# A change to a kernel

A Trainium2 kernel in raw Bass. Each change is traced through the code before it is run; then its result is given, and at the end why.

## The kernel

This version passes the check below. Parts that the changes do not touch are left out, as marked.

~~~python
from contextlib import ExitStack
import numpy as np
import concourse.bass as bass
from concourse import mybir
F32 = mybir.dt.float32
F16 = mybir.dt.float16
BF16 = mybir.dt.bfloat16
I32 = mybir.dt.int32
ACT = mybir.ActivationFunctionType
ALU = mybir.AluOpType
AX = mybir.AxisListType
P = 128
B, N, D = 8, 1024, 64
NT = N // P
HEADS, HID = 8, 128
E = 64
HALF = 512
NEG = -1.0e30
LOWEST = -3.0e38
SPLIT = 4096.0
# ... lines 21 to 23 left out
FREE = 1
class Mem:
    def __init__(self, nc, ctx, tag=""):
        self.nc, self.ctx, self.tag, self.sems = nc, ctx, tag, []
    def sb(self, name, shape, dt=F32):
        return self.ctx.enter_context(self.nc.sbuf_tensor(self.tag + name, shape, dt))
    def ps(self, name, shape, dt=F32):
        return self.ctx.enter_context(self.nc.psum_tensor(self.tag + name, shape, dt))
    def sem(self, name):
        if not self.sems:
            self.ctx.callback(self.clear)
        self.sems.append(self.nc.alloc_semaphore(self.tag + name))
        return self.sems[-1]
# ... lines 37 to 39 left out
def cols(i, width=P):
    return slice(i * width, (i + 1) * width)
def apart(eng, c):
    eng.sem_inc(c["passed"], 1)
def make_constants(nc, c):
    with ExitStack() as ctx:
        m = Mem(nc, ctx)
        zeroed = m.sem("ident_zeroed")
# ... lines 48 to 50 left out
            def _(pool):
                pool.memset(c["ident"][:, :], 0.0).then_inc(zeroed, 1)
                pool.wait_ge(zeroed, 1)
                pool.affine_select(out=c["ident"][:, :], in_=c["ident"][:, :], compare_op=ALU.not_equal, fill=1.0,
                                   base=0, pattern=[[-1, P]], channel_multiplier=1).then_inc(built, 1)
                pool.wait_ge(built, 1)
                pool.tensor_copy(c["ident16"][:, :], c["ident"][:, :]).then_inc(built, 1)
                pool.wait_ge(built, 2)
# ... lines 59 to 63 left out
            def _(sp):
                for dst, src in pairs:
                    sp.dma_start(dst, src).then_inc(loaded, 16)
                sp.wait_ge(loaded, 16 * len(pairs))
def layer_norm(nc, X, tag, pairs=(), out=None):
    CH = 4
    with ExitStack() as ctx:
# ... lines 71 to 77 left out
        S = {k: m.sem("ln_" + k + tag) for k in ("sum", "mean", "centred", "centred_pool", "squared", "square_sum",
                                                 "var", "std", "rstd", "done", "done_pool", "stored")}
# ... lines 80 to 86 left out
        DVE, POOL = slice(0, GD), slice(GD, G)
        with nc.Block() as block:
# ... lines 89 to 103 left out
            def _(dve):
# ... lines 105 to 123 left out
                def scale(k):
# ... lines 125 to 138 left out
            def _(pool):
# ... lines 140 to 143 left out
                def scale(k):
# ... lines 145 to 154 left out
            def _(act):
                for k in range(CH + 1):
                    if k < CH:
                        act.wait_ge(S["centred"], k + 1)
                        act.wait_ge(S["centred_pool"], k + 1)
                        act.activation(sq[:, k, :, :], rows(k, slice(0, G)), ACT.Square).then_inc(S["squared"], 1)
                    if k:
                        act.wait_ge(S["var"], k)
                        act.activation(std[:, k - 1, :], var[:, k - 1, :], ACT.Sqrt).then_inc(S["std"], 1)
def l0_prepare(nc, w, X, st):
    LANES = 2
    with ExitStack() as ctx:
        m = Mem(nc, ctx)
        W2 = m.sb("W2", [D, 2 * D])
        WT2 = m.sb("WT2", [D, 2 * D])
        wvec = m.sb("wvec", [D, 3])
        ones = m.sb("ones0", [P, P])
# ... lines 172 to 193 left out
        def each_lane(eng, steps, ahead=()):
            def pair(b, last=False):
# ... lines 196 to 209 left out
        S = {k: m.sem("l0_" + k) for k in (
            "projected", "projected_n", "projected_c", "projected_g", "ht_copied", "slope", "lrelu", "h_copied", "masked", "nmax", "alpha_exp", "alpha_inv", "alpha", "alphaT_ps",
            "alphaT", "agg_ps", "agg", "agg_exp", "agg_relu", "he", "edge_ps", "q", "Tse", "beta_t", "beta32",
            "beta_hi", "beta", "se_ps", "c_lg", "c_max", "c_sub", "c_exp", "c_sum", "c_inv", "c_ready",
            "cT_ps", "batch")}
        c_stored = [m.sem(f"l0_c_stored{l}") for l in range(LANES)]
        with nc.Block() as block:
# ... lines 217 to 239 left out
            def _(dve):
# ... lines 241 to 275 left out
                def agg(b, l):
# ... lines 277 to 279 left out
                    pairs = psN_[l][:, HALF:HALF + E].rearrange("p (j i) -> p j i", i=2)
# ... lines 281 to 300 left out
                def coef_logits(b, l):
# ... lines 302 to 309 left out
                    dve.tensor_tensor(out=alT_[l][:, :, :], in0=alT_[l][:, :, :],
                                      in1=cst_[l][:, 0, :].unsqueeze(2).broadcast_to([P, NT, E]),
                                      op=ALU.subtract).then_inc(S["c_sub"], 1)
                def coef_scale(b, l):
# ... lines 314 to 317 left out
                    dve.reciprocal(cst_[l][:, 1, :], cst_[l][:, 0, :]).then_inc(S["c_inv"], 1)
# ... lines 319 to 324 left out
            def _(act):
                act.sem_inc(S["beta_t"], LANES)
                act.sem_inc(S["batch"], LANES)
                for l in range(LANES):
                    act.sem_inc(c_stored[l], 16)
                def slope(b, l):
                    act.wait_ge(S["projected_n"], b + 1)
                    act.activation(lg_[l][:, :], psN_[l][:, :], ACT.Copy, scale=0.2).then_inc(S["slope"], 1)
# ... lines 333 to 351 left out
                def edge_tanh(b, l):
                    act.wait_ge(S["edge_ps"], b + 1)
                    act.activation(small_[l][:, 4:5], psN_[l][:, 0:1], ACT.Copy, scale=0.5).then_inc(S["q"], 1)
# ... lines 355 to 364 left out
                def copy_coefs(b, l):
                    act.wait_ge(S["cT_ps"], b + 1)
                    act.wait_ge(c_stored[l], 8 * (b - l) + 16)
                    act.activation(cT_[l][:, :], psN_[l][0:E, :], ACT.Copy).then_inc(S["batch"], 1)
# ... lines 369 to 371 left out
            def _(pe):
                pe.sem_inc(S["projected_g"], LANES)
                ident = st["ident"]
# ... lines 375 to 404 left out
                def alpha(b, l):
                    pe.wait_ge(S["alpha"], b + 1)
                    apart(pe, st)
                    for t in range(NT):
                        last = pe.transpose(psN_[l][:, cols(t, E)], al_[l][0:E, cols(t)], ident[0:E, 0:E])
# ... lines 410 to 424 left out
                def coefs(b, l):
                    pe.wait_ge(S["c_ready"], b + 1)
                    apart(pe, st)
                    for t in range(NT):
                        last = pe.transpose(psN_[l][0:E, cols(t)], alT_[l][:, t, :], ident[:, :])
                    last.then_inc(S["cT_ps"], 1)
                each_lane(pe, [project_nodes, project_gate, alpha, agg, edge, edge_score, project_ht, project_h, coefs],
                          ahead=(project_ht, project_h))
def l0_industry(nc, w, st, adjT, IND):
    PARTS = 4
    with ExitStack() as ctx:
        m = Mem(nc, ctx)
        xT = m.sb("xTi", [D, B, N])
# ... lines 438 to 443 stand in the diff
        psI = [m.ps(f"psI{i}", [P, B, D]) for i in range(2)]
        w_loaded, x_loaded = m.sem("ind_w_loaded"), [m.sem(f"ind_x_loaded{k}") for k in range(PARTS)]
        adj_loaded = [m.sem("adjrow_loaded0"), m.sem("adjrow_loaded1")]
# ... lines 447 to 452 stand in the diff
                sp.dma_start(Wi[:, :], w["Wind"]).then_inc(w_loaded, 16)
                for k in range(PARTS):
                    sp.dma_start(xT[:, cols(k, B // PARTS), :], w["xT"][:, cols(k, B // PARTS), :])\
                        .then_inc(x_loaded[k], 16)
                sp.dma_start(adjT[:, :, :], w["adjT"]).then_inc(adjT_loaded, 16)
                for t in range(NT):
# ... lines 459 to 464 stand in the diff
                    dve.wait_ge(adj_loaded[t % 2], 16 * (t // 2 + 1))
                    dve.tensor_scalar(out=st["neg"][:, t, :], in0=adj[:, t % 2, :], scalar1=0.0, scalar2=NEG,
                                      op0=ALU.is_equal, op1=ALU.mult).then_inc(deg_part, 1)
                    dve.tensor_reduce(out=deg[:, t:t + 1], in_=adj[:, t % 2, :], axis=AX.X, op=ALU.add)\
                        .then_inc(deg_part, 1)
                dve.wait_ge(deg_part, 2 * NT)
# ... lines 471 to 473 left out
                dve.reciprocal(rdeg[:, :], deg[:, :]).then_inc(deg_ready, 1)
            @block.tensor
            def _(pe):
# ... lines 477 to 485 left out
                pe.wait_ge(adjT_loaded, 16)
                pe.wait_ge(y_ready, B)
                for t in range(NT):
                    if t >= 2:
                        pe.wait_ge(ind_ready, t - 1)
                    for j in range(NT):
                        last = pe.matmul(psI[t % 2][:, :, :], adjT[:, j, cols(t)], Y[:, j, :, :],
# ... lines 493 to 495 left out
            def _(act):
                for b in range(B):
                    act.wait_ge(y_ps, b + 1)
                    act.activation(Y[:, :, b, :], psY[b % 2][:, :, :], ACT.Copy).then_inc(y_ready, 1)
                act.wait_ge(deg_ready, 1)
                for t in range(NT):
                    act.wait_ge(ind_ps, t + 1)
                    act.activation(IND[:, t, :, :], psI[t % 2][:, :, :], ACT.Copy, scale=rdeg[:, t:t + 1])\
                        .then_inc(ind_ready, 1)
def l0_edges(nc, st, gT, y):
# ... lines 506 to 508 left out
    with ExitStack() as ctx:
# ... lines 510 to 518 left out
        sel = m.sem("sel_step")
        c_loaded = [m.sem(f"edge_c_loaded{k}") for k in range(RING)]
        S = {k: m.sem("edge_" + k) for k in ("beta", "v", "relu", "exp", "elu", "y", "summed", "g")}
# ... lines 522 to 664 left out
def l0_combine(nc, w, st, X, IND, gT):
    LANES = 2
    with ExitStack() as ctx:
# ... lines 668 to 681 left out
        S = {k: m.sem("comb_" + k) for k in ("ind", "g", "tr", "indT", "fc1", "fc2", "tanh1", "tanh2", "t", "diff", "w", "w1",
                                             "gN", "d", "d2", "d3", "x")}
# ... lines 684 to 689 left out
        with nc.Block() as block:
            @block.sync
            def _(sp):
                sp.dma_start(X[:, :, :, :], w["x"]).then_inc(x_loaded, 16)
            @block.tensor
            def _(pe):
# ... lines 696 to 700 left out
                def turn(b, l):
                    pe.wait_ge(S["ind"], b + 1)
                    pe.wait_ge(S["g"], b + 1)
                    pe.wait_ge(S["tanh2"], b + 1)
                    apart(pe, st)
                    for t in range(NT):
                        pe.transpose(psF[l][0:D, cols(t)], indb[l][:, t, :], st["ident"][:, :])
                        last = pe.transpose(psGn[l][:, t, :], gb[l][:, cols(t)], st["ident"][0:D, 0:D])
                    last.then_inc(S["tr"], 1)
# ... lines 710 to 742 left out
            def _(dve):
# ... lines 744 to 748 left out
                def subtract(b, l):
# ... lines 750 to 769 left out
                def add_x(b, l):
                    dve.wait_ge(x_loaded, 16)
                    dve.wait_ge(S["d3"], b + 1)
                    dve.tensor_tensor(out=X[:, :, b, :], in0=X[:, :, b, :], in1=d[l][:, :, :], op=ALU.add)\
                        .then_inc(S["x"], 1)
                each_lane(dve, [stage_industry, copy_g, subtract, subtract_tanh, to_sigmoid, weigh, add_g, add_x])
def layer0(nc, w, c, X):
    with ExitStack() as ctx:
# ... lines 778 to 780 left out
        with ExitStack() as inner:
            mi = Mem(nc, inner)
            adjT = mi.sb("adjT0", [P, NT, N])
# ... lines 784 to 790 left out
        st["crows"] = nc.dram_tensor("coef_rows", [B * E, N], F32).ap()
# ... lines 792 to 796 left out
BIAS, SCALE_P, SCALE_N, WOUT = HID, HID + 1, HID + 2, HID + 3
WLIN = WOUT + D
SLOPE = 0.01
def l1_prepare(nc, w, c, X, st):
    with ExitStack() as ctx:
# ... lines 802 to 809 left out
        psC = m.ps("psC", [P, D])
        psX = [m.ps(f"psX{i}", [P, N], F16) for i in range(2)]
        S = {k: m.sem("l1p_" + k) for k in ("x_hi", "x_lo", "m_ps", "m_abs", "m_max", "pow2", "inv", "scale", "ms",
                                            "m_hi", "m_lo", "mask", "bb", "w_ps", "lin", "xt_ps", "xt_act", "xt_dve")}
# ... lines 814 to 863 left out
            def _(pool):
                pool.wait_ge(S["m_abs"], 2)
                pool.partition_all_reduce(top[:, 1, :], top[:, 0, :], P, bass.bass_isa.ReduceOp.max)\
                    .then_inc(S["m_max"], 1)
                pool.wait_ge(S["lin"], 1)
                pool.tensor_copy(st["H2"][:, :, :, :].rearrange("p t b f -> p (t b) f"),
                                 lin[:, :].unsqueeze(1).broadcast_to([P, NT * B, D])).then_inc(S["mask"], 1)
# ... lines 871 to 893 left out
            def _(act):
                act.wait_ge(S["m_ps"], 1)
                act.activation(Ms[:, :, :], psM[:, :, :], ACT.Abs).then_inc(S["m_abs"], 1)
                for b in range(B):
                    act.wait_ge(S["xt_ps"], b + 1)
                    act.activation(st["XT1"][D:P, b, :], psX[b % 2][0:D, :], ACT.Copy).then_inc(S["xt_act"], 1)
                    act.activation(st["XT1"][0:D, b, :], psX[b % 2][0:D, :], ACT.Copy).then_inc(S["xt_act"], 1)
def l1_heads(nc, c, st):
    U = B * HEADS
    RING = 4
    with ExitStack() as ctx:
# ... lines 905 to 930 left out
        S = {k: m.sem("l1_" + k) for k in (
            "scales", "weights", "g_ps", "g_hi", "g_lo", "gt_ps", "gt", "scores", "masked", "bias", "exps", "hi", "lo",
            "o_ps", "rinv32", "rinv_hi", "rinv", "r_ps", "r_copied", "o_scaled", "y_ps", "y", "h2_ps", "h2")}
# ... lines 934 to 947 left out
        with nc.Block() as block:
            @block.sync
            def _(sp):
                def turn(u, t, first=False):
# ... lines 952 to 967 left out
            def _(pool):
                def low(u, t, first=False):
                    g, half, r = NT * u + t, t // 4, t % 4
                    pool.wait_ge(S["hi"], g + 1)
                    if not first or half:
                        pool.wait_ge(lo_turned[r], 16 * (2 * u + half))
                    pool.tensor_tensor(out=Ln[:, r, :], in0=Z[:, r, :], in1=Hn[:, r, :], op=ALU.subtract)\
                        .then_inc(S["lo"], 1)
# ... lines 976 to 982 left out
                    pool.tensor_copy(TW[q][:, :], tab[:, u % HEADS, :]).then_inc(S["weights"], 1)
# ... lines 984 to 1097 left out
            def _(act):
# ... lines 1099 to 1103 left out
                def high(u, t, early=False):
                    g, half, r = NT * u + t, t // 4, t % 4
                    act.wait_ge(S["exps"], g + 1)
                    if not early:
                        act.wait_ge(S["lo"], g - 3)
                        act.wait_ge(hi_turned[r], 16 * (2 * u + half))
                    act.activation(Hn[:, r, :], Z[:, r, :], ACT.Copy).then_inc(S["hi"], 1)
                def g_high(u):
                    act.wait_ge(S["g_ps"], u + 1)
                    act.activation(gg[:, :, 0:D], psG[:, :].rearrange("p (t f) -> p t f", f=D), ACT.Copy,
                                   scale=1.0 / SPLIT).then_inc(S["g_hi"], 1)
                def relu(i, q, early=False):
                    act.wait_ge(S["y_ps"], i + 1)
                    if not early:
                        act.wait_ge(S["h2_ps"], i)
                    act.activation(yr[:, :], psY[:, :], ACT.Relu, bias=TW[q][:, BIAS:BIAS + 1], scale=1.0 - SLOPE)\
                        .then_inc(S["y"], 1)
# ... lines 1121 to 1144 left out
            def _(dve):
# ... lines 1146 to 1154 left out
                def bias(u, q, t):
# ... lines 1156 to 1186 left out
                def scale(i, early=False):
# ... lines 1188 to 1237 left out
def l1_output(nc, c, X, H2, bout):
    with ExitStack() as ctx:
        m = Mem(nc, ctx, "out_")
        neg, ident = c["neg"], c["ident"]
# ... lines 1242 to 1244 left out
        sc = m.sb("sc", [P, 4])
# ... lines 1246 to 1249 left out
            def _(act):
                h = H2[:, :, :, :].rearrange("p (k t) b f -> p k (t b f)", k=4)
                for k in range(4):
                    act.activation(Z[:, k, :], h[:, k, :], ACT.Abs).then_inc(absd, 1)
            @block.gpsimd
            def _(pool):
                pool.wait_ge(part_max, 5)
                pool.partition_all_reduce(top[:, 1:2], top[:, 0:1], P, bass.bass_isa.ReduceOp.max).then_inc(all_max, 1)
# ... lines 1258 to 1296 left out
        psE = [m.ps(f"psE{i}", [P, HALF]) for i in range(2)]
# ... lines 1298 to 1300 left out
        S = {k: m.sem(k) for k in (
            "h_hi", "h_lo", "xt_ps", "xt", "xg", "scores", "masked", "bias", "exps", "transposed", "hi", "lo",
            "o_ps", "ot", "on_ps", "rinv", "o1", "o2", "o3", "x")}
# ... lines 1304 to 1309 left out
        with nc.Block() as block:
            @block.gpsimd
            def _(pool):
                def add_x(i, b, half):
                    pool.wait_ge(S["o3"], i + 1)
                    dst = X[:, 4 * half:4 * half + 4, b, :]
                    pool.tensor_tensor(out=dst, in0=dst, in1=o3[:, :, :], op=ALU.add).then_inc(S["x"], 1)
# ... lines 1317 to 1325 left out
            def _(pe):
                def turn(b, q):
                    pe.wait_ge(S["h_lo"], b + 1)
                    for t in range(NT):
                        last = pe.transpose(psB16[:, cols(t)], HP[q][:, t, :], c["ident16"][:, :])
                    last.then_inc(S["xt_ps"], 1)
# ... lines 1332 to 1405 left out
            def _(act):
                def copy_turned(b, q):
                    act.wait_ge(S["xt_ps"], b + 1)
                    act.activation(XG[q][:, :], psB16, ACT.Copy).then_inc(S["xg"], 1)
                def exps(b, q, t):
                    act.wait_ge(S["bias"], NT * b + t + 1)
                    act.activation(Z[:, t % 4, :], Z[:, t % 4, :], ACT.Exp, bias=nb[:, t % 4:t % 4 + 1],
                                   scale=sc[:, 2:3], accum_out=rs[q][:, t:t + 1]).then_inc(S["exps"], 1)
                def high(b, t, first=False):
                    g = NT * b + t
                    half = t // 4
                    if t % 4 == 0 and not first:
                        act.wait_ge(S["o_ps"], 2 * b + half - 1)
                    for k in range(2):
                        act.wait_ge(S["transposed"], 2 * g + k + 1)
                        act.activation(EH[half][:, 4 * k:4 * k + 4, cols(t % 4)],
                                       psE[k][:, :].rearrange("p (j n) -> p j n", n=P), ACT.Copy).then_inc(S["hi"], 1)
                def copy_output(i, early=False):
# ... lines 1424 to 1426 left out
                    act.activation(OT[:, :], psA[:, :], ACT.Copy).then_inc(S["ot"], 1)
# ... lines 1428 to 1445 left out
            def _(dve):
                def split(b, q):
# ... lines 1448 to 1452 left out
                    dve.scalar_tensor_tensor(out=HP[q][:, :, D:2 * D], in0=h, scalar=sc[:, 0:1],
                                             in1=HP[q][:, :, 0:D], op0=ALU.mult, op1=ALU.subtract).then_inc(S["h_lo"], 1)
# ... lines 1455 to 1466 left out
                def bias(b, t):
                    dve.wait_ge(S["masked"], NT * b + t + 1)
                    dve.tensor_scalar(out=nb[:, t % 4:t % 4 + 1], in0=mx[:, t % 4:t % 4 + 1], scalar1=sc[:, 3:4],
                                      scalar2=LN_PEAK, op0=ALU.mult, op1=ALU.add).then_inc(S["bias"], 1)
                def low(b, t, between=None):
                    g = NT * b + t
                    half = t // 4
                    for k in range(2):
                        if k and between:
                            bias(between[0], between[2])
                        dve.wait_ge(S["hi"], 2 * g + k + 1)
                        dve.tensor_tensor(out=EL[half][:, 4 * k:4 * k + 4, cols(t % 4)],
                                          in0=psE[k][:, :].rearrange("p (j n) -> p j n", n=P),
                                          in1=EH[half][:, 4 * k:4 * k + 4, cols(t % 4)],
                                          op=ALU.subtract).then_inc(S["lo"], 1)
                def normalise(i, q, half):
                    dve.wait_ge(S["exps"], 4 * i + 4)
                    dve.reciprocal(rinv[:, :], rs[q][:, 4 * half:4 * half + 4]).then_inc(S["rinv"], 1)
# ... lines 1485 to 1489 left out
                def finish(i):
# ... lines 1491 to 1495 left out
                    dve.wait_ge(S["x"], i + FREE)
# ... lines 1497 to 1523 left out
                for t in range(2):
                    mask(0, 0, t)
                    bias(0, t)
# ... lines 1527 to 1530 left out
def layer1_weights(m, w):
    o = {"WhT": m.sb("WhT", [P, HEADS, 2, D]), "bh": m.sb("bh", [P, HEADS]), "bout": m.sb("bout", [P, D]),
         "tab": m.sb("tab", [P, HEADS, TAB])}
    pairs = [(o["tab"][:, :, WOUT:WOUT + D], w["Wout"]), (o["bh"][:, :], w["bh"]),
             (o["bout"][:, :], w["bout"].partition_broadcast(P))]
    for k in range(2):
        pairs += [(o["WhT"][:, :, k, :], w["WhT"]), (o["tab"][k * D:k * D + D, :, 0:HID], w["Wh"])]
    return o, pairs
def layer1(nc, w, c, X):
    with ExitStack() as ctx:
        m = Mem(nc, ctx)
        H2 = m.sb("H2", [P, NT, B, D])
        with ExitStack() as inner:
            mi = Mem(nc, inner)
            st = dict(c, H2=H2, XT1=mi.sb("XT1", [P, B, N], F16), XT2=mi.sb("XT2", [P, B, N], F16),
                      XP=mi.sb("XP", [P, NT, B, 2 * D], F16), M12=mi.sb("M12", [P, HEADS, D], F16),
                      tab=w["l1"]["tab"])
            l1_prepare(nc, w, c, X, st)
# ... lines 1549 to 1665 stand in the diff
    R = D + 1
    with ExitStack() as ctx:
        m = Mem(nc, ctx, "add_")
        neg, ident = c["neg"], c["ident"]
        Xb = [m.sb(f"Xb{q}", [P, NT, D]) for q in range(2)]
        Tb = [m.sb(f"Tb{q}", [D, N]) for q in range(2)]
# ... lines 1672 to 1684 left out
        psS = [m.ps(f"psT{i}", [P, N]) for i in range(2)]
        psE = [m.ps(f"psU{i}", [P, HALF]) for i in range(2)]
        psA = m.ps("psO", [R, HALF])
        psV = m.ps("psV", [P, HALF])
        psN = psV[:, 0:4 * R].rearrange("p (t r) -> p t r", r=R)
        S = {k: m.sem("at_" + k) for k in (
            "ones", "t_ps", "t", "v_ps", "v", "e1_ps", "e1", "e2_ps", "masked", "na", "bias", "relu",
            "joined", "exps", "transposed", "ev0", "ev1", "o_ps", "ot", "on_ps", "rinv", "o1", "o2", "oexp", "o3", "x")}
        staged = [m.sem(f"at_staged{q}") for q in range(2)]
# ... lines 1694 to 1701 left out
        def later(b, q, t, ahead, last=False):
            t = t + ahead
            return (b, q, t) if t < NT else None if last else (b + 1, 1 - q, t - NT)
        with nc.Block() as block:
            @block.sync
            def _(sp):
                def stage(b, q):
                    sp.dma_start(Xb[q][:, :, :], X[:, :, bass.ds(b, 1), :].squeeze(2)).then_inc(staged[q], 16)
                def unit(b, q, first=False, ending=False, last=False):
                    if not ending:
                        sp.wait_ge(S["t_ps"], 2 * b + 2)
                        apart(sp, c)
                        stage(b + 2, q)
                stage(0, 0)
                stage(1, 1)
                phases(sp, unit)
            @block.gpsimd
            def _(pool):
                def join(b, q, t):
                    g = NT * b + t
                    pool.wait_ge(S["relu"], g + 1)
                    pool.tensor_tensor(out=Z[:, t, :], in0=Z[:, t, :], in1=up[:, t % 2, :], op=ALU.add)\
                        .then_inc(S["joined"], 1)
                def add_x(b):
                    pool.wait_ge(S["o3"], b + 1)
                    pool.tensor_tensor(out=X[:, :, b, :], in0=X[:, :, b, :], in1=o2[:, :, :], op=ALU.add)\
                        .then_inc(S["x"], 1)
# ... lines 1729 to 1735 left out
                pool.sem_inc(S["x"], FREE)
                for q in range(2):
                    pool.memset(Hb[q][:, :, D:R], 1.0).then_inc(S["ones"], 1)
# ... lines 1739 to 1743 left out
            def _(pe):
# ... lines 1745 to 1762 left out
                def prepare_v(b, q):
                    for t in range(NT):
                        last = pe.matmul(psV[:, cols(t, D)], Tb[q][:, cols(t)], W3T[:, :], start=True, stop=True)
                    last.then_inc(S["v_ps"], 1)
                def transpose(b, t, first=False):
                    g = NT * b + t
                    pe.wait_ge(S["exps"], g + 1)
                    for k in range(2):
                        if not (first and t == 0):
                            pe.wait_ge(S[f"ev{k}"], g)
                        for j in range(4):
                            end = pe.transpose(psE[k][:, cols(j)], Z[:, t, cols(4 * k + j)], ident[:, :])
                        end.then_inc(S["transposed"], 1)
# ... lines 1776 to 1789 left out
                def turn(i):
                    pe.wait_ge(S["ot"], i + 1)
                    for t in range(4):
                        last = pe.transpose(psN[:, t, :], OT[:, cols(t)], ident[0:R, 0:R])
                    last.then_inc(S["on_ps"], 1)
# ... lines 1795 to 1845 left out
            def _(act):
# ... lines 1847 to 1853 left out
                def rise(b, q, t, early=False):
# ... lines 1855 to 1858 left out
                    act.activation(up[:, t % 2, :], Z[:, t, :], ACT.Relu, bias=e1[q][:, t:t + 1],
                                   scale=(1.0 - SLOPE) / SLOPE).then_inc(S["relu"], 1)
# ... lines 1861 to 1895 left out
            def _(dve):
# ... lines 1897 to 1918 left out
                def bias(b, q, half, early=False):
# ... lines 1920 to 1922 left out
                    if not early:
                        dve.wait_ge(S["bias"], i)
                    apart(dve, c)
                    dve.scalar_tensor_tensor(out=na[:, :], in0=mx[:, r], scalar=-(1.0 - SLOPE) / SLOPE, in1=e1[q][:, r],
                                             op0=ALU.mult, op1=ALU.subtract).then_inc(S["na"], 1)
                    dve.wait_ge(S["na"], i + 1)
                    dve.scalar_tensor_tensor(out=nb[:, r], in0=na[:, :], scalar=0.0, in1=mx[:, r],
                                             op0=ALU.min, op1=ALU.subtract).then_inc(S["bias"], 1)
# ... lines 1931 to 1937 left out
                def normalise(i, half):
                    dve.wait_ge(S["on_ps"], i + 1)
                    dve.reciprocal(ri[:, :], psN[:, :, D]).then_inc(S["rinv"], 1)
# ... lines 1941 to 1944 left out
                def finish(b):
                    dve.wait_ge(S["oexp"], b + 1)
                    dve.tensor_scalar(out=oe[:, :, :], in0=oe[:, :, :], scalar1=1.0, scalar2=-1.0, op0=ALU.min,
                                      op1=ALU.add).then_inc(S["o2"], 1)
                    dve.wait_ge(S["o2"], b + 1)
                    dve.wait_ge(S["x"], b + FREE)
                    apart(dve, c)
                    dve.scalar_tensor_tensor(out=o2[:, :, :], in0=o[:, :, :], scalar=0.0, in1=oe[:, :, :],
                                             op0=ALU.max, op1=ALU.add).then_inc(S["o3"], 1)
                def unit(b, q, first=False, ending=False, last=False):
                    for t in range(NT):
# ... lines 1956 to 1969 left out
                        if t == 4 and not ending:
                            dve.wait_ge(S["relu"], NT * (b + 1))
# ... lines 1972 to 1995 left out
def layer3(nc, w, c, X):
    with ExitStack() as ctx:
# ... lines 1998 to 2001 left out
        with ExitStack() as inner:
            mi = Mem(nc, inner)
            psA = mi.ps("psA3", [D, 2, P])
            ones, rep, a_ps, done = (mi.sem("l3_" + k) for k in ("ones", "rep", "a_ps", "a"))
            with nc.Block() as block:
                @block.vector
                def _(dve):
                    dve.memset(a3b[:, :, :], 1.0).then_inc(ones, 1)
                    dve.wait_ge(ones, 1)
                    for k in range(2):
                        dve.tensor_scalar(out=a3b[:, k, :], in0=a3b[:, k, :], scalar1=a3[:, k:k + 1], scalar2=None,
                                          op0=ALU.mult).then_inc(rep, 1)
                    dve.wait_ge(a_ps, 1)
                    for k in range(2):
                        dve.tensor_copy(A[k][:, :], psA[:, k, :]).then_inc(done, 1)
                @block.tensor
                def _(pe):
                    pe.wait_ge(rep, 2)
                    for k in range(2):
                        last = pe.matmul(psA[:, k, :], W3[:, :], a3b[:, k, :], start=True, stop=True)
                    last.then_inc(a_ps, 1)
        l3_attention(nc, c, X, W3T, A)
LAYERS = {0: layer0, 1: layer1, 2: layer2, 3: layer3}
WEIGHTS = {1: layer1_weights, 2: layer2_weights, 3: layer3_weights}
def build(nc, w, out, layers=(0, 1, 2, 3)):
    with ExitStack() as ctx:
        m = Mem(nc, ctx)
        X = m.sb("X", [P, NT, B, D])
        c = {"ident": m.sb("ident", [P, P]), "ident16": m.sb("ident16", [P, P], F16),
# ... lines 2031 to 2037 stand in the diff
            with ExitStack() as own:
                w[f"l{n}"], pairs = WEIGHTS[n](Mem(nc, own), w)
                layer_norm(nc, X, f"_{last}", pairs)
                LAYERS[n](nc, w, c, X)
        layer_norm(nc, X, f"_{layers[-1]}", out=out)
def host_layout(v):
    x, adj, H = v["x"], v["adj"], v["L0_gnn_H"]
    tiles = lambda a: a.reshape(NT, P, *a.shape[1:])
    return {
# ... lines 2047 to 2049 left out
        "adjT": tiles(adj.T).transpose(1, 0, 2),
        "H": tiles(H).transpose(1, 0, 2),
        "HT": H.T,
        "W0": v["L0_gnn_W"], "W0T": v["L0_gnn_W"].T, "Wind": v["L0_gnn_W_ind"],
        "a_node": v["L0_gnn_a_node"][:, None], "a_gn": v["L0_gnn_a_gn"][:, None], "a_ge": v["L0_gnn_a_ge"][:, None],
        "fcW": v["L0_gnn_fcW"], "fcb": v["L0_gnn_fcb"][:, None], "av": v["L0_gnn_av"][:, None],
        "Wh": v["L1_gnn_Wh"].transpose(1, 0, 2),
        "WhT": v["L1_gnn_Wh"].transpose(2, 0, 1),
        "bh": v["L1_gnn_bh"].T,
        "Wout": v["L1_gnn_W_out"].reshape(HEADS, HID, D).transpose(1, 0, 2),
# ... lines 2060 to 2066 stand in the diff
    import concourse.bacc as bacc
    from concourse.bass_utils import run_bass_kernel_spmd
    nc = bacc.Bacc("TRN2", target_bir_lowering=False, num_devices=1)
    arrays, w = {}, {}
    for name, a in host_layout({k: np.asarray(v) for k, v in inputs.items()}).items():
        a = np.ascontiguousarray(a)
        arrays["in_" + name] = a
        w[name] = nc.dram_tensor("in_" + name, a.shape, mybir.dt.from_np(a.dtype), kind="ExternalInput").ap()
    out = nc.dram_tensor("out_x", [P, NT, B, D], F32, kind="ExternalOutput").ap()
# ... lines 2076 to 2079 left out
~~~

## The check

Each version is built for the chip and then run in the instruction-level simulator with its race detector on. The run must end, and the outputs must be finite and agree with the reference within bounds. A version can fail by a data race, a semaphore race, a deadlock, NaN or inf, wrong values, a read of memory that it has not written, or a refusal by the build. The simulator fills memory that was never written with NaN and refuses most reads of bytes that still belong to an earlier tile.

## Change 1, to the kernel above

~~~diff
--- before.py
+++ after.py
@@ -438,6 +438,7 @@
         Wi = m.sb("Wi", [D, D])
         Y = m.sb("Yi", [P, NT, B, D])
         adj = m.sb("adjn", [P, 2, N])
+        adjH = m.sb("adjH", [P, NT, N], F16)
         deg = m.sb("deg", [P, NT])
         rdeg = m.sb("rdeg", [P, NT])
         psY = [m.ps(f"psY{i}", [P, NT, D]) for i in range(2)]
@@ -447,6 +448,7 @@
         adjT_loaded = m.sem("adjT_loaded")
         y_ps, y_ready, ind_ps, ind_ready = (m.sem("ind_" + k) for k in ("y_ps", "y", "ps", "ready"))
         deg_part, deg_ready = m.sem("deg_part"), m.sem("deg_ready")
+        adj_cast, adj_stored = m.sem("adj_cast"), m.sem("adj_stored")
         with nc.Block() as block:
             @block.sync
             def _(sp):
@@ -459,6 +461,14 @@
                     if t >= 2:
                         sp.wait_ge(deg_part, 2 * t - 2)
                     sp.dma_start(adj[:, t % 2, :], w["adj"][:, t, :]).then_inc(adj_loaded[t % 2], 16)
+                sp.wait_ge(adj_cast, NT)
+                sp.dma_start(w["adjT16"].rearrange("p (t n) -> p t n", n=N), adjH[:, :, :]).then_inc(adj_stored, 16)
+                sp.wait_ge(adj_stored, 16)
+            @block.gpsimd
+            def _(pool):
+                pool.wait_ge(adjT_loaded, 16)
+                for t in range(NT):
+                    pool.tensor_copy(adjH[:, t, :], adjT[:, t, :]).then_inc(adj_cast, 1)
             @block.vector
             def _(dve):
                 for t in range(NT):
@@ -1549,117 +1559,230 @@
             l1_heads(nc, c, st)
         l1_output(nc, c, X, H2, w["l1"]["bout"])
 def layer2_weights(m, w):
-    o = {k: m.sb(k, shape) for k, shape in (("adjT2", [P, NT, N]), ("W1a", [P, P]), ("W1b", [P, P]), ("W2b", [P, P]),
+    o = {k: m.sb(k, shape) for k, shape in (("W1a", [P, P]), ("W1b", [P, P]), ("W2b", [P, P]), ("W2n", [P, P]),
                                             ("b1", [P, 1]), ("b2", [P, 1]), ("b2r", [P, 2, D]), ("iv", [1, B, D]))}
+    o["adj16"] = m.sb("adj16", [P, NT, N], F16)
     pairs = [(o["iv"][:, b, :], w["iv"]) for b in range(B)]
     for k in range(2):
         blk = slice(k * D, k * D + D)
         pairs += [(o["W1a"][blk, blk], w["W1T"][0:D, :]), (o["W1b"][blk, blk], w["W1T"][D:2 * D, :]),
-                  (o["W2b"][blk, blk], w["W2T"]), (o["b1"][blk, :], w["b1"]), (o["b2"][blk, :], w["b2"]),
-                  (o["b2r"][:, k, :], w["b2row"].partition_broadcast(P))]
-    return o, pairs + [(o["adjT2"][:, :, :], w["adjT"])]
+                  (o["W2b"][blk, blk], w["W2T"]), (o["W2n"][blk, blk], w["W2"]), (o["b1"][blk, :], w["b1"]),
+                  (o["b2"][blk, :], w["b2"]), (o["b2r"][:, k, :], w["b2row"].partition_broadcast(P))]
+    return o, pairs + [(o["adj16"][:, :, :], w["adjT16"].rearrange("p (t n) -> p t n", n=N))]
 def layer2(nc, w, c, X):
     STEPS, PAIRS = 3, B // 2
+    LAST = PAIRS * (STEPS - 1)
+    ALL = PAIRS * STEPS
     with ExitStack() as ctx:
         m = Mem(nc, ctx)
         o = w["l2"]
-        adjT, b1, b2, b2r = o["adjT2"], o["b1"], o["b2"], o["b2r"]
-        W1a, W1b, W2 = o["W1a"], o["W1b"], o["W2b"]
+        adj16, b1, b2, b2r = o["adj16"], o["b1"], o["b2"], o["b2r"]
+        W1a, W1b, W2, W2n = o["W1a"], o["W1b"], o["W2b"], o["W2n"]
+        W12 = m.sb("W12", [P, P])
+        b12 = m.sb("b12", [P, 1])
+        ones = m.sb("ones2", [P, P])
         V = m.sb("V", [P, NT, B, D])
-        VT = m.sb("VT", [P, PAIRS, N])
+        VH = m.sb("VH", [P, PAIRS, NT, P], F16)
+        VL = m.sb("VL", [P, PAIRS, NT, P], F16)
+        HT = m.sb("HT", [P, PAIRS, N])
         EF = m.sb("EF", [P, N])
-        HT = m.sb("HT", [P, N])
-        psE, psH, psT, psN = (m.ps(k, [P, N]) for k in ("psE2", "psH2", "psT2", "psN2"))
-        zeroed, copied, started = m.sem("l2_zeroed"), m.sem("l2_copied"), m.sem("l2_started")
-        S = {k: m.sem("l2_" + k) for k in ("vt0_ps", "vt0", "eff_ps", "eff", "h_ps", "h", "v_ps", "vt", "v")}
+        peak = m.sb("peak2", [P, PAIRS])
+        bound = m.sb("bound2", [P, PAIRS, 2])
+        sc = m.sb("sc2", [P, PAIRS])
+        unsc = m.sb("unsc2", [P, PAIRS])
+        psE, psH, psN = (m.ps(k, [P, N]) for k in ("psE2", "psH2", "psN2"))
+        psC = [m.ps(f"psC2{q}", [P, P]) for q in range(2)]
+        S = {k: m.sem("l2_" + k) for k in (
+            "zeroed", "copied", "started", "peak", "c_ps", "bound", "pow2", "unsc", "sc", "hi", "lo", "w_ps", "w12", "b12",
+            "vt_ps", "vt", "eff_ps", "eff", "h_ps", "h", "v_ps", "v", "x")}
+        def both(p):
+            return slice(2 * p, 2 * p + 2)
         with nc.Block() as block:
             @block.gpsimd
             def _(pool):
-                for n, k in enumerate((W1a, W1b, W2)):
-                    pool.memset(k[0:D, D:P], 0.0).then_inc(zeroed, 1)
-                    pool.wait_ge(zeroed, 2 * n + 1)
-                    pool.memset(k[D:P, 0:D], 0.0).then_inc(zeroed, 1)
-                    pool.wait_ge(zeroed, 2 * n + 2)
+                for n, k in enumerate((W1a, W1b, W2, W2n)):
+                    pool.memset(k[0:D, D:P], 0.0).then_inc(S["zeroed"], 1)
+                    pool.wait_ge(S["zeroed"], 2 * n + 1)
+                    pool.memset(k[D:P, 0:D], 0.0).then_inc(S["zeroed"], 1)
+                    pool.wait_ge(S["zeroed"], 2 * n + 2)
+                pool.memset(ones[:, :], 1.0).then_inc(S["zeroed"], 1)
+                pool.wait_ge(S["zeroed"], 9)
             @block.vector
             def _(dve):
-                dve.sem_inc(S["v"], FREE)
-                for p in range(PAIRS):
-                    pair = slice(2 * p, 2 * p + 2)
-                    dve.tensor_copy(V[:, :, pair, :], X[:, :, pair, :]).then_inc(copied, 1)
-                    dve.wait_ge(copied, p + 1)
-                    dve.tensor_copy(V[0:1, 0, pair, :], o["iv"][:, pair, :]).then_inc(started, 1)
-                for p in range(PAIRS):
-                    dve.wait_ge(S["vt0_ps"], p + 1)
-                    dve.tensor_copy(VT[:, p, :], (psE, psH, psT, psN)[p][:, :]).then_inc(S["vt0"], 1)
-                with dve.Fori(0, STEPS) as s:
-                    for p in range(PAIRS):
-                        i = PAIRS * s + p
-                        dve.wait_ge(S["v_ps"], i + 1 + FREE)
-                        dve.tensor_scalar(out=VT[:, p, :], in0=psT[:, :], scalar1=b2[:, 0:1], scalar2=None, op0=ALU.add)\
-                            .then_inc(S["vt"], 1)
-                        dve.tensor_tensor(out=V[:, :, 2 * p:2 * p + 2, :].rearrange("p t b f -> p t (b f)"),
-                                          in0=psN[:, :].rearrange("p (t c) -> p t c", c=P),
-                                          in1=b2r[:, :, :].rearrange("p b f -> p (b f)").unsqueeze(1)
-                                          .broadcast_to([P, NT, P]), op=ALU.add).then_inc(S["v"], 1)
-                dve.wait_ge(S["v"], STEPS * PAIRS + FREE)
-                dve.tensor_tensor(out=X[:, :, :, :].rearrange("p t b f -> p (t b f)"),
-                                  in0=X[:, :, :, :].rearrange("p t b f -> p (t b f)"),
-                                  in1=V[:, :, :, :].rearrange("p t b f -> p (t b f)"), op=ALU.add).then_inc(copied, 1)
+                def start(p):
+                    dve.tensor_copy(V[:, :, both(p), :], X[:, :, both(p), :]).then_inc(S["copied"], 1)
+                    dve.wait_ge(S["copied"], p + 1)
+                    dve.tensor_copy(V[0:1, 0, both(p), :], o["iv"][:, both(p), :]).then_inc(S["started"], 1)
+                    dve.wait_ge(S["started"], p + 1)
+                def find_peak(p):
+                    dve.tensor_reduce(out=peak[:, p:p + 1], in_=V[:, :, both(p), :], axis=AX.XYZ, op=ALU.max,
+                                      apply_absolute_value=True).then_inc(S["peak"], 1)
+                def find_scale(n):
+                    p = n % PAIRS
+                    dve.wait_ge(S["c_ps"], n + 1)
+                    dve.tensor_scalar(out=bound[:, p, 0:1], in0=psC[n % 2][:, 0:1], scalar1=2.0 ** -40, scalar2=None,
+                                      op0=ALU.max).then_inc(S["bound"], 1)
+                    dve.wait_ge(S["bound"], n + 1)
+                    dve.tensor_scalar(out=bound[:, p, 1:2].bitcast(I32), in0=bound[:, p, 0:1].bitcast(I32),
+                                      scalar1=0x7F800000, scalar2=None, op0=ALU.bitwise_and).then_inc(S["pow2"], 1)
+                    dve.wait_ge(S["pow2"], n + 1)
+                    dve.tensor_scalar(out=unsc[:, p:p + 1], in0=bound[:, p, 1:2], scalar1=2.0 ** -14, scalar2=None,
+                                      op0=ALU.mult).then_inc(S["unsc"], 1)
+                    dve.wait_ge(S["unsc"], n + 1)
+                    dve.reciprocal(sc[:, p:p + 1], unsc[:, p:p + 1]).then_inc(S["sc"], 1)
+                def low(n):
+                    p = n % PAIRS
+                    dve.wait_ge(S["hi"], n + 1)
+                    dve.scalar_tensor_tensor(out=VL[:, p, :, :].rearrange("p t (b f) -> p t b f", f=D),
+                                             in0=V[:, :, both(p), :], scalar=sc[:, p:p + 1],
+                                             in1=VH[:, p, :, :].rearrange("p t (b f) -> p t b f", f=D),
+                                             op0=ALU.mult, op1=ALU.subtract).then_inc(S["lo"], 1)
+                def add_bias(i):
+                    p = i % PAIRS
+                    dve.wait_ge(S["v_ps"], i + 1)
+                    dve.tensor_tensor(out=V[:, :, both(p), :].rearrange("p t b f -> p t (b f)"),
+                                      in0=psN[:, :].rearrange("p (t c) -> p t c", c=P),
+                                      in1=b2r[:, :, :].rearrange("p b f -> p (b f)").unsqueeze(1)
+                                      .broadcast_to([P, NT, P]), op=ALU.add).then_inc(S["v"], 1)
+                    dve.wait_ge(S["v"], i + 1)
+                def add_x(p):
+                    dve.tensor_tensor(out=X[:, :, both(p), :], in0=X[:, :, both(p), :], in1=V[:, :, both(p), :],
+                                      op=ALU.add).then_inc(S["x"], 1)
+                for p in range(2):
+                    start(p)
+                    find_peak(p)
+                find_scale(0)
+                low(0)
+                start(2)
+                find_peak(2)
+                find_scale(1)
+                low(1)
+                start(3)
+                find_peak(3)
+                dve.wait_ge(S["w_ps"], 1)
+                dve.tensor_copy(W12[:, :], psE[:, 0:P]).then_inc(S["w12"], 1)
+                dve.tensor_tensor(out=b12[:, :], in0=psE[:, P:P + 1], in1=b1[:, :], op=ALU.add).then_inc(S["b12"], 1)
+                for n in (2, 3):
+                    find_scale(n)
+                    low(n)
+                for i in range(ALL):
+                    add_bias(i)
+                    if i < LAST:
+                        find_peak(i % PAIRS)
+                        find_scale(i + PAIRS)
+                        low(i + PAIRS)
+                    else:
+                        add_x(i % PAIRS)
+                dve.wait_ge(S["x"], PAIRS)
             @block.tensor
             def _(pe):
-                pe.sem_inc(S["v_ps"], FREE)
-                for p in range(PAIRS):
-                    pe.wait_ge(started, p + 1)
-                    for t in range(NT):
-                        last = pe.transpose((psE, psH, psT, psN)[p][:, cols(t)],
-                                            V[:, t, 2 * p:2 * p + 2, :].rearrange("p b f -> p (b f)"), c["ident"][:, :])
-                    last.then_inc(S["vt0_ps"], 1)
-                pe.wait_ge(S["vt0"], PAIRS)
-                pe.wait_ge(zeroed, 6)
-                def effects(s, p):
-                    i = PAIRS * s + p
-                    pe.wait_ge(S["eff"], i + FREE)
+                def turn(p):
+                    pe.wait_ge(S["started"], p + 1)
+                    if p >= 2:
+                        pe.wait_ge(S["vt"], p - 1)
+                    for t in range(NT):
+                        last = pe.transpose((psH, psN)[p % 2][:, cols(t)],
+                                            V[:, t, both(p), :].rearrange("p b f -> p (b f)"), c["ident"][:, :])
+                    last.then_inc(S["vt_ps"], 1)
+                def weights():
+                    pe.matmul(psE[:, 0:P], W2n[:, :], W1a[:, :], start=True, stop=True)
+                    pe.matmul(psE[:, P:P + 2], W1a[:, :], b2[:, 0:1].broadcast_to([P, 2]), start=True, stop=True)\
+                        .then_inc(S["w_ps"], 1)
+                def sum_peaks(n):
+                    p = n % PAIRS
+                    pe.wait_ge(S["peak"], n + 1)
+                    if n >= 2:
+                        pe.wait_ge(S["bound"], n - 1)
+                    pe.matmul(psC[n % 2][:, 0:2], ones[:, :], peak[:, p:p + 1].broadcast_to([P, 2]),
+                              start=True, stop=True).then_inc(S["c_ps"], 1)
+                def effects(i):
+                    p = i % PAIRS
+                    if i:
+                        pe.wait_ge(S["eff"], i)
+                    pe.wait_ge(S["lo"], i + 1)
                     for j in range(NT):
-                        for hf in range(2):
-                            last = pe.matmul(psE[:, cols(hf, HALF)],
-                                             V[:, j, 2 * p:2 * p + 2, :].rearrange("p b f -> p (b f)"),
-                                             adjT[:, j, cols(hf, HALF)], start=(j == 0), stop=(j == NT - 1))
+                        for v in (VH, VL):
+                            for hf in range(2):
+                                last = pe.matmul(psE[:, cols(hf, HALF)], v[:, p, j, :], adj16[:, j, cols(hf, HALF)],
+                                                 start=(j == 0 and v is VH), stop=(j == NT - 1 and v is VL))
                     last.then_inc(S["eff_ps"], 1)
-                def update(s, p):
-                    i = PAIRS * s + p
-                    pe.wait_ge(S["eff"], i + 1 + FREE)
+                def update(i):
+                    p = i % PAIRS
+                    if i:
+                        pe.wait_ge(S["h"], i)
+                    if i < PAIRS:
+                        pe.wait_ge(S["vt"], PAIRS)
                     for hf in range(2):
-                        pe.matmul(psH[:, cols(hf, HALF)], W1a[:, :], VT[:, p, cols(hf, HALF)], start=True, stop=False)
+                        pe.matmul(psH[:, cols(hf, HALF)], (W12 if i >= PAIRS else W1a)[:, :], HT[:, p, cols(hf, HALF)],
+                                  start=True, stop=False)
+                    pe.wait_ge(S["eff"], i + 1)
+                    for hf in range(2):
                         last = pe.matmul(psH[:, cols(hf, HALF)], W1b[:, :], EF[:, cols(hf, HALF)], start=False, stop=True)
                     last.then_inc(S["h_ps"], 1)
-                def output(s, p):
-                    i = PAIRS * s + p
+                def output(i):
                     pe.wait_ge(S["h"], i + 1)
-                    pe.wait_ge(S["v"], i + FREE)
-                    for hf in range(2):
-                        pe.matmul(psT[:, cols(hf, HALF)], W2[:, :], HT[:, cols(hf, HALF)], start=True, stop=True)
-                    for t in range(NT):
-                        last = pe.matmul(psN[:, cols(t)], HT[:, cols(t)], W2[:, :], start=True, stop=True)
+                    if i:
+                        pe.wait_ge(S["v"], i)
+                    for t in range(NT):
+                        last = pe.matmul(psN[:, cols(t)], HT[:, i % PAIRS, cols(t)], W2[:, :], start=True, stop=True)
                     last.then_inc(S["v_ps"], 1)
-                with pe.Fori(0, STEPS) as s:
-                    pe.wait_ge(S["v"], PAIRS * s + FREE)
-                    effects(s, 0)
-                    for p in range(PAIRS):
-                        update(s, p)
-                        if p + 1 < PAIRS:
-                            effects(s, p + 1)
-                        output(s, p)
+                pe.wait_ge(S["zeroed"], 9)
+                turn(0)
+                turn(1)
+                sum_peaks(0)
+                turn(2)
+                sum_peaks(1)
+                weights()
+                turn(3)
+                pe.wait_ge(S["w12"], 1)
+                pe.wait_ge(S["b12"], 1)
+                effects(0)
+                sum_peaks(2)
+                sum_peaks(3)
+                for i in range(ALL):
+                    update(i)
+                    if 1 <= i <= LAST:
+                        sum_peaks(i - 1 + PAIRS)
+                    if i + 1 < ALL:
+                        effects(i + 1)
+                    output(i)
             @block.scalar
             def _(act):
-                act.sem_inc(S["eff"], FREE)
-                with act.Fori(0, STEPS) as s:
-                    for p in range(PAIRS):
-                        i = PAIRS * s + p
-                        act.wait_ge(S["eff_ps"], i + 1)
-                        act.activation(EF[:, :], psE[:, :], ACT.Copy).then_inc(S["eff"], 1)
-                        act.wait_ge(S["h_ps"], i + 1)
-                        act.wait_ge(S["v_ps"], i + FREE)
-                        act.activation(HT[:, :], psH[:, :], ACT.Relu, bias=b1[:, 0:1]).then_inc(S["h"], 1)
+                def copy_turned(p):
+                    act.wait_ge(S["vt_ps"], p + 1)
+                    act.activation(HT[:, p, :], (psH, psN)[p % 2][:, :], ACT.Copy).then_inc(S["vt"], 1)
+                def high(n):
+                    p = n % PAIRS
+                    act.wait_ge(S["sc"], n + 1)
+                    act.activation(VH[:, p, :, :].rearrange("p t (b f) -> p t b f", f=D), V[:, :, both(p), :], ACT.Copy,
+                                   scale=sc[:, p:p + 1]).then_inc(S["hi"], 1)
+                def copy_effects(i):
+                    act.wait_ge(S["eff_ps"], i + 1)
+                    if i:
+                        act.wait_ge(S["h_ps"], i)
+                    act.activation(EF[:, :], psE[:, :], ACT.Copy, scale=unsc[:, i % PAIRS:i % PAIRS + 1])\
+                        .then_inc(S["eff"], 1)
+                def relu(i):
+                    act.wait_ge(S["h_ps"], i + 1)
+                    if i >= PAIRS:
+                        act.wait_ge(S["v_ps"], i - PAIRS + 1)
+                    act.activation(HT[:, i % PAIRS, :], psH[:, :], ACT.Relu, bias=(b12 if i >= PAIRS else b1)[:, 0:1])\
+                        .then_inc(S["h"], 1)
+                copy_turned(0)
+                copy_turned(1)
+                high(0)
+                copy_turned(2)
+                high(1)
+                copy_turned(3)
+                copy_effects(0)
+                high(2)
+                high(3)
+                relu(0)
+                for i in range(1, ALL):
+                    copy_effects(i)
+                    relu(i)
+                    if i <= LAST:
+                        high(i - 1 + PAIRS)
 def l3_attention(nc, c, X, W3T, A):
     AHEAD = 5
     SLOPE = 0.2
@@ -2031,7 +2154,7 @@
              "built": m.sem("ident_built"), "passed": m.sem("passed"),
              "neg": m.sb("neg", [P, NT, N], BF16)}
         make_constants(nc, c)
-        w = dict(w)
+        w = dict(w, adjT16=nc.dram_tensor("adjT16", [P, NT * N], F16).ap())
         with ExitStack() as first:
             LAYERS[layers[0]](nc, w, c, X)
         for last, n in zip(layers, layers[1:]):
@@ -2060,7 +2183,7 @@
         "bout": v["L1_gnn_b_out"][None, :],
         "iv": v["L2_gnn_intervention_value"],
         "W1T": v["L2_gnn_W1"].T, "b1": v["L2_gnn_b1"][:, None],
-        "W2T": v["L2_gnn_W2"].T, "b2": v["L2_gnn_b2"][:, None], "b2row": v["L2_gnn_b2"][None, :],
+        "W2T": v["L2_gnn_W2"].T, "W2": v["L2_gnn_W2"], "b2": v["L2_gnn_b2"][:, None], "b2row": v["L2_gnn_b2"][None, :],
         "W3": v["L3_gnn_W"], "W3T": v["L3_gnn_W"].T, "a3": v["L3_gnn_a"].reshape(2, D).T,
     }
 def kernel(**inputs):
~~~

### Trace

1. Hunks in order.
 - l0_industry buffers: new `adjH` [P,8,1024] F16, 16 KiB per partition; semaphores `adj_cast`, `adj_stored`.
 - l0_industry code: a gpsimd block casts `adjT` to `adjH`; sync stores it to `w["adjT16"]` and waits.
 - layer2_weights: `adjT2` (32 KiB) becomes `adj16` F16 (16 KiB); `W2n` added.
 - layer2: rewritten without `Fori`. `V` is split into fp16 `VH`/`VL` under scale `sc`; `HT` is per pair; `W12`/`b12` replace `VT`; PSUM is `psE`, `psH`, `psN`, `psC[2]`; there are 23 semaphores.
 - build: internal DRAM tensor `adjT16`. host_layout: key `W2`.

2. `adjT16`: who writes it before the read? Pool waits `adjT_loaded` 16 and makes 8 casts, each incrementing `adj_cast`. SP waits 8, stores all [P, NT*N], and waits `adj_stored` 16. The Trainium skill's DMA page says the full increment means the data has landed. The read is in layer 2's `pairs`, loaded in a `layer_norm` two layers later. The key is placed in `w` before `LAYERS[layers[0]]` is called. `adjT` and `adjH` are both SBUF, so GpSimd may touch them. SP reaches `adj_cast` after its eight row loads, whose `deg_part` waits do not depend on Pool. Closed.

3. Space. Layer 0 grows by 16 KiB beside X 16, neg 16, adjT 32, xTi 32, Yi 16, adjn 8 and IND (size not printed, 16 if shaped as used): about 152 KiB with adjH. The rest of `st` is left out, so the total cannot be formed. In layer 2 `adj16` saves 16 KiB, VH+VL take 16 and HT grows by 12 while VT (16) goes; no pressure shows.

4. PSUM space: psE, psH and psN are 4 KiB each, six banks. Two `psC` of 512 B fit in the remaining two. Do they share a bank? `sum_peaks(3)` may write psC[1] while `find_scale(2)` reads psC[0]; in one bank that would collide. The two are distinct `psum_tensor` allocations and a bank is free for each; the allocator's rounding is not printed. This stays a residual risk, not a finding.

5. Weights algebra. Before: VT = W2·h + b2, then psH = W1aᵀ·VT. A matmul gives lhsTᵀ·rhs, so the combined stationary must be W2ᵀ·W1a. `pe.matmul(psE[:, 0:P], W2n, W1a)` gives W2nᵀ·W1a with W2n = W2 blocks: right. b12 = W1aᵀ·b2 + b1: right. Both groups use start=True in one bank. The second clears bits, not data, and nothing accumulates later, so the first result survives. Off-diagonal blocks: four matrices × 2 memsets plus `ones` gives zeroed = 9, and PE waits 9 first. `W2n` diagonal blocks come from `w["W2"]`.

6. Start-up by hand. DVE: start(0), peak(0), start(1), peak(1); started = 2, peak = 2. PE: turn(0) into psH, turn(1) into psN, `sum_peaks(0)` → c_ps 1. DVE find_scale(0) → sc 1. ACT: copy_turned(0), copy_turned(1), high(0) → hi 1. DVE low(0) → lo 1, then start(2) → started 3. PE turn(2): started ≥ 3 and vt ≥ 1, met. sum_peaks(1): peak 2, met. DVE find_scale(1), then low(1) needs hi 2; ACT copy_turned(2) has vt_ps 3, then high(1). DVE start(3), and waits w_ps. PE `weights()` was issued before turn(3), so w_ps = 1 does not depend on started 4. No cycle.

7. Next: PE waits w12 and b12, then effects(0) with lo ≥ 1. That orders psE's reuse after both DVE reads. sum_peaks(2) waits bound ≥ 1 and sum_peaks(3) bound ≥ 2; both are met. DVE low(2) needs hi 3, which ACT issues after copy_effects(0), needing eff_ps 1: issued by PE before. update(0): vt ≥ 4 and eff ≥ 1. vt ≥ 4 also frees psH and psN from the turns.

8. Loop i=0: effects(1) needs eff 1, lo 2; output(0) needs h 1. DVE add_bias(0) gets v_ps 1, find_peak(0) → peak 5, find_scale(4) waits c_ps 5. PE i=1: update(1) needs h 1 and eff 2 (ACT copy_effects(1) needs eff_ps 2, h_ps 1), then sum_peaks(4) needs peak 5: met by output(0). ACT after relu(1) does high(4); low(4) proceeds. Middle i=4: update(4) uses W12 with HT[0] from relu(0), h ≥ 4; sum_peaks(7) needs peak 8, made after add_bias(3), whose output(3) is earlier on PE. Last i=8: PE sum_peaks(11), ACT high(11); DVE's last low is i=7 → 11. Twelve of each; i=11 skips effects(12). No deadlock.

9. Overwrites. Does find_scale(i+4) overwrite `unsc[p]` while ACT's copy_effects(i) reads it? DVE passed v_ps i+1; PE reached output(i) after waiting eff i+1, which copy_effects(i) raises. Closed. The right `unsc` for i=5: high(5), which waited sc 6, runs in ACT iteration 2, and the next write follows add_bias(5). VH/VL[p] rewritten for n = i+4: behind v_ps i+1, after effects(i) on PE. V rewritten in add_bias(i): high(i) was observed through hi in low(i), and low(i) through lo in effects(i), ahead of v_ps i+1. peak[p]: read by sum_peaks(n-4), observed through c_ps.

10. HT: relu(i) writes slot p after h_ps i+1 (update has read it) and v_ps i-3 (output of the previous round has read it). EF: copy_effects(i) waits h_ps i, since update(i-1) read it. psE: eff ≥ i. psH: h ≥ i. psN: v ≥ i. psC: bound ≥ n-1, exactly the read two back. Closed.

11. Same-engine reads after writes: VectorE pages warn that these need a semaphore. find_scale waits bound, pow2, unsc between steps; low reads sc after hi, which follows sc through ACT; add_x follows a v wait; find_peak follows started or v. `W12` and `b12` are not read by DVE. All covered.

12. Numbers. c = sum over partitions of peaks ≥ max|V|; masking with 0x7F800000 gives pow2 with c/pow2 < 2. sc = 2^14/pow2, so |V·sc| < 2^15, below fp16's 65504. Even if c is 128 times the largest value, hi plus lo keep about 20 bits. The floor 2^-40 stops a zero division. The first matmul per half starts with VH, j=0; the last ends with VL, j=7; the halves are in separate banks. Scaling back by unsc is exact. An fp16 adjacency is exact for 0/1 entries; the input routine is left out, but a real entry would cost only 2^-11.

13. Operand legality: fp16 pairs in effects, fp32 pairs elsewhere; one PSUM input per VectorE instruction; ScalarE scale as a [P,1] pointer. The bitwise op takes I32 views, and the Trainium skill says immediates are raw bits in that mode. `AX.XYZ` covers three free dimensions. The `apply_absolute_value` keyword is not shown elsewhere; it is a small build risk.

14. Weighing: no wait lacks its increment, no buffer is reused early, and the algebra holds. The riskiest new access is `unsc`/`sc` rewriting beneath ScalarE, closed by `pe.wait_ge(S["eff"], i + 1)` ahead of v_ps. Residual doubts are psC bank placement and unseen layer-0 space. The forecast is a pass.

Verdict before the run: it passes the check (chance of passing: 80 in 100).

### Result

The version passed the check. It also gave the right result on a Trainium2 chip.

## Why change 1 passed

A near version failed with a data race:

~~~text
PsumBankConflict: PSUM bank conflict (core 0): DVE READ(psC2) and the earlier PE WRITE(psC2) both use PSUM bank 6, partitions 0-31, and nothing orders them: the earlier instruction is PE instruction #10824 and engine DVE is only synchronized with PE instructions through #10823.
Prior Instruction I-8833 :  PE Matmult wait:S[l2_peak]>=4 out=[dt.float32@psC2_set+6:[[128, 128], [1, 2]]] in=[dt.float32@peak2_set+3:[[4, 128], [0, 2]], dt.float32@ones2_set:[[128, 128], [1, 128]]] start_tensor_calc=True stop_tensor_calc=True tile_size=(128, 128) tile_position=(0, 0)  update:S[l2_c_ps]++1
[cut]
~~~

From that version to this one:

~~~diff
--- before.py
+++ after.py
@@ -1592,5 +1592,5 @@
         unsc = m.sb("unsc2", [P, PAIRS])
         psE, psH, psN = (m.ps(k, [P, N]) for k in ("psE2", "psH2", "psN2"))
-        psC = m.ps("psC2", [P, P])
+        psC = [m.ps(f"psC2{q}", [P, P]) for q in range(2)]
         S = {k: m.sem("l2_" + k) for k in (
             "zeroed", "copied", "started", "peak", "c_ps", "bound", "pow2", "unsc", "sc", "hi", "lo", "w_ps", "w12", "b12",
@@ -1621,5 +1621,5 @@
                     p = n % PAIRS
                     dve.wait_ge(S["c_ps"], n + 1)
-                    dve.tensor_scalar(out=bound[:, p, 0:1], in0=psC[:, 2 * p:2 * p + 1], scalar1=2.0 ** -40, scalar2=None,
+                    dve.tensor_scalar(out=bound[:, p, 0:1], in0=psC[n % 2][:, 0:1], scalar1=2.0 ** -40, scalar2=None,
                                       op0=ALU.max).then_inc(S["bound"], 1)
                     dve.wait_ge(S["bound"], n + 1)
@@ -1692,5 +1692,7 @@
                     p = n % PAIRS
                     pe.wait_ge(S["peak"], n + 1)
-                    pe.matmul(psC[:, 2 * p:2 * p + 2], ones[:, :], peak[:, p:p + 1].broadcast_to([P, 2]),
+                    if n >= 2:
+                        pe.wait_ge(S["bound"], n - 1)
+                    pe.matmul(psC[n % 2][:, 0:2], ones[:, :], peak[:, p:p + 1].broadcast_to([P, 2]),
                               start=True, stop=True).then_inc(S["c_ps"], 1)
                 def effects(i):
~~~

The easiest break was the peak-sum bank. `sum_peaks(2)` and `sum_peaks(3)` stand back to back on PE, while DVE's `find_scale(2)` waits only `dve.wait_ge(S["c_ps"], n + 1)`, that is 3. So the matmul for n = 3 can run while DVE reads the sum for n = 2.

In the near version both used the single `psC`, in different columns of bank 6. Its message names a PE matmul with `wait:S[l2_peak]>=4` and `peak2_set+3`, which is n = 3; the DVE read is likely the one in `find_scale(2)`, since DVE was synchronized only through #10823, one short of #10824.

The rule comes from the message and from the Trainium skill's PSUM page: two engines may not touch one bank and quadrant at once, even at disjoint columns.

Here `psC = [m.ps(f"psC2{q}", [P, P]) for q in range(2)]` puts neighbouring n in separate tensors, and `pe.wait_ge(S["bound"], n - 1)` makes the write for n wait for the read of n - 2, the last user of the same tensor. The split is what removes the reported conflict. The wait restates an order that `pe.wait_ge(S["peak"], n + 1)` already gives, since on DVE the `find_peak` that raises that count comes after `find_scale(n - 2)`; a version with the split alone was not run.

The trace in hindsight. Step 4 decides it: it names the exact pair, `sum_peaks(3)` against `find_scale(2)`. Step 10 closes reuse with "bound ≥ n-1", which is true, though the wait on `peak` already orders it. Step 4 left bank placement open; the pass means the simulator saw no conflict between the two `psC` tensors, which fits separate banks. Step 14 called `unsc`/`sc` the riskiest access, while the near run shows it was `psC`. The pass also settles step 3's unseen layer-0 space and step 13's `apply_absolute_value` for this build. Step 12's fp16 adjacency rested on left-out inputs; the accepted values support it for the test's data. The recounts hold: 23 semaphores, 152 KiB, six banks plus two, and twelve scale rounds.

To carry over. When matmuls for successive rounds are issued ahead of the VectorE reads of their results, check PSUM sharing by bank and quadrant rather than by column, and check that each bank's next write waits for its last read.
